# A change to a kernel

A Trainium2 kernel in raw Bass. Each change is traced through the code before it is run; then its result is given, and at the end why.

## The inputs

From the reference program:

~~~python
kernel_name = 'mk_seq_preln_d2_jaxref_r8_71c4a5'
~~~

The reference program's inputs, by name, type and shape:

~~~text
L0_attn_hidden_states: float32 [4, 512, 256]
L0_attn_W_in: float32 [4384, 256]
L0_attn_conv_w: float32 [2304, 4]
L0_attn_conv_b: float32 [2304]
L0_attn_dt_bias: float32 [32]
L0_attn_A_log: float32 [32]
L0_attn_D_param: float32 [32]
L0_attn_norm_w: float32 [2048]
L0_attn_W_out: float32 [256, 2048]
L0_ffn_w1: float32 [704, 256]
L0_ffn_w2: float32 [704, 256]
L0_ffn_w3: float32 [256, 704]
L1_attn_W_qkv: float32 [256, 768]
L1_attn_W_o: float32 [256, 256]
L1_ffn_gate_w: float32 [64, 256]
L1_ffn_e_bias: float32 [64]
L1_ffn_w1: float32 [64, 128, 256]
L1_ffn_w2: float32 [64, 256, 128]
L1_ffn_shared_up_w: float32 [512, 256]
L1_ffn_shared_down_w: float32 [256, 512]
~~~

## The kernel

This version passes the check below. Parts that the changes do not touch are left out, as marked.

~~~python
from contextlib import ExitStack
import numpy as np
import concourse.bass as bass
from concourse import mybir
ALU = mybir.AluOpType
ACT = mybir.ActivationFunctionType
AX = mybir.AxisListType
F32 = mybir.dt.float32
F16 = mybir.dt.float16
BF16 = mybir.dt.bfloat16
U32 = mybir.dt.uint32
P = 128
B, L, D = 4, 512, 256
T = L // P
KD = D // P
NTOK = B * L
H, HP, N = 32, 64, 128
INTER = H * HP
TAPS = 4
XS, BC, CC, DTC = INTER, 2 * INTER, 2 * INTER + N, 2 * INTER + 2 * N
PROJ = DTC + H
CT = (INTER + 2 * N) // P
G = 4
GH = H // G
GF = INTER // G
GK = GF // P
UNITS = T * G
# ... lines 28 to 34 left out
AQ = 4
AGROUPS = [(t, q) for half in range(2) for t in range(T) for q in range(half * 2, half * 2 + 2)]
AUNITS = [(g, t, q * AQ + h, T // (t + 1) or 1) for g, (t, q) in enumerate(AGROUPS)
# ... lines 38 to 41 left out
SH = 512
ST = SH // P
# ... lines 44 to 56 left out
        self.sem, self.step, self.per_row, self.start = sem, step, per_row, start
        self.total = 0
    def inc(self, instruction):
        self.total += 1
        instruction.then_inc(self.sem, self.step)
# ... lines 62 to 64 left out
    def upto(self, k, b=0):
        value = (self.start + k + b * self.per_row) * self.step
        assert value > 0
        return value
# ... lines 69 to 86 left out
def build(nc, a, per_row):
    with ExitStack() as ctx:
        signals = {}
        def sb(name, shape, dt=F32):
            return ctx.enter_context(nc.sbuf_tensor(name, shape, dt))
        def signal(name, step=1, start=0):
            s = Signal(ctx.enter_context(nc.semaphore(name)), step, per_row.get(name, 0), start)
            signals[name] = s
            return s
# ... lines 96 to 101 stand in the diff
        small = {}
        for group, fields in (("consts", CONSTS), ("params", PARAMS)):
            whole = small[group] = sb(group, [P, sum(fields.values())])
            first = 0
            for name, width in fields.items():
                small[name] = whole[:, first:first + width]
                first += width
        convw = small["convw"].rearrange("p (c t) -> p c t", c=CT)
        convb, dtb, expA, dpar, normw = (small[n] for n in ("convb", "dtb", "alog", "dpar", "normw"))
        gw = small["gw"].rearrange("p (k e) -> p k e", k=KD)
        ebias, ident, ones, iota8, iota64 = (small[n] for n in ("ebias", "ident", "ones", "iota8", "iota64"))
        upto_ = small["upto"]
        before = small["before"]
        slot0 = small["slot0"]
        noslot = small["noslot"]
        sum0 = small["sum0"]
        tokid, eps = small["tokid"], small["eps"]
# ... lines 119 to 121 left out
        identb = sb("identb", [P, P], BF16)
# ... lines 123 to 126 left out
        xb = sb("xb", [P, T, D])
# ... lines 128 to 137 left out
        pool_a = joint[:, KD * PROJ:KD * PROJ + T * INTER]
        pool_b = sb("pool_b", [P, T * INTER])
        pool_c = sb("pool_c", [P, 8192])
        def carve(buf, at, n, dt=F32):
            ap = buf[:, at:at + n]
            return ap if dt == F32 else ap.bitcast(dt)
        xdt = [carve(pool_a, i * 2048, 2048).rearrange("p (t f) -> p t f", t=T) for i in range(2)]
        Lx = carve(pool_a, 4096, 1024).rearrange("p (h i) -> p h i", h=GH)
# ... lines 146 to 153 stand in the diff
        sx = carve(pool_b, 6656, GF)
        dbuf = [carve(pool_b, 7168 + i * 512, 512) for i in range(2)]
        szT = [carve(pool_c, i * 2048, 2048).rearrange("p (c n) -> p c n", c=T) for i in range(2)]
        conv = [carve(pool_c, 4096 + i * 512, 512) for i in range(2)]
        xsf = [carve(pool_c, 5120 + i * 512, 512) for i in range(2)]
        gs = [carve(pool_c, 6144 + i * 512, 512) for i in range(2)]
        g2 = carve(pool_c, 7168, 512)
        ssqT = carve(pool_c, 7680, 512)
# ... lines 162 to 164 left out
        v_dt = sb("v_dt", [P, T, H])
        u_dt = sb("u_dt", [P, T, H])
        l_dt = sb("l_dt", [P, T, H])
# ... lines 168 to 176 stand in the diff
        ys_, yo = xn[:, 0:2, :].rearrange("p t n -> p (t n)"), xn[:, 2:4, :].rearrange("p t n -> p (t n)")
        pob = sb("pob", [P, T, D])
        h_hi = carve(pool_c, 0, 512, F16).rearrange("p (k n) -> p k n", k=KD)
        h_lo = carve(pool_c, 512, 512, F16).rearrange("p (k n) -> p k n", k=KD)
        sg = [carve(pool_c, 1024 + i * 512, 512) for i in range(2)]
        hid = [carve(pool_c, 2048 + i * 512, 512) for i in range(2)]
        hh = carve(pool_c, 3072, FT * 256, F16).rearrange("p (f n) -> p f n", f=FT)
        hl = carve(pool_c, 3072 + FT * 256, FT * 256, F16).rearrange("p (f n) -> p f n", f=FT)
        qks = carve(pool_a, 0, AH * L, BF16).rearrange("p (h s n) -> p h s n", s=2, h=AH)
        qs, ks = qks[:, :, 0], qks[:, :, 1]
        parts = [carve(pool_b, i * 1536, 1536, BF16).rearrange("p (s n) -> p s n", s=6) for i in range(2)]
        rest = [carve(pool_b, 3072 + i * L, L) for i in range(2)]
        vt = carve(pool_b, 4096, T * AH * AV).rearrange("p (t h n) -> p t h n", t=T, h=AH)
        pT = [carve(pool_c, at, 512) for at in (0, 512, 1024, 3840, 4352, 4864, 5376, 6144)]
        oT = [carve(pool_c, 3584 + i * P, P) for i in range(2)]
        yat = carve(pool_c, 1536, T * D).rearrange("p (t n) -> p t n", t=T)
        yT = carve(pool_c, 2560, KD * L).rearrange("p (k n) -> p k n", k=KD)
        wq = carve(pool_c, 6144, KD * D).rearrange("p (k n) -> p k n", k=KD)
        wk = carve(pool_c, 6656, KD * D).rearrange("p (k n) -> p k n", k=KD)
        wv = carve(pool_c, 7168, KD * D).rearrange("p (k n) -> p k n", k=KD)
        wo = carve(pool_c, 7680, KD * D).rearrange("p (k n) -> p k n", k=KD)
# ... lines 198 to 232 left out
        in_pool_c = pool_c.shape[1] // (BLOCK_T * D)
        part_sum = [[carve(pool_c, n * BLOCK_T * D, BLOCK_T * D) if n < in_pool_c
# ... lines 235 to 241 left out
        pro_act = signal("pro_act")
# ... lines 243 to 245 left out
        x_loaded = signal("x_loaded", 16)
        late_loaded = signal("late_loaded", 16)
        xnext_loaded = signal("xnext_loaded", 16)
        stored = signal("stored", 16, start=1)
        dstep = signal("dstep")
        settled = signal("settled")
        pstep = signal("pstep")
        ln_stats, ln_rstd, ln_xn, ln_T, ln_done = (signal(n) for n in ("ln_stats", "ln_rstd", "ln_xn", "ln_T", "ln_done"))
        h_lo_done = signal("h_lo_done")
# ... lines 255 to 262 stand in the diff
        g_ready, g_sq, ssq_mm, ssq_read, out_mm, po_read = (signal(n) for n in ("g_ready", "g_sq", "ssq_mm", "ssq_read", "out_mm", "po_read"))
        ms_mm, ms_ready, rms_rstd = signal("ms_mm"), signal("ms_ready"), signal("rms_rstd")
# ... lines 265 to 268 left out
        s_mm, max_done, mp_done, mT_mm, mrow_done, sT_mm, exp_done, pv_mm, oT_done, o_mm, o_done = (
            signal(n) for n in ("s_mm", "max_done", "mp_done", "mT_mm", "mrow_done", "sT_mm", "exp_done", "pv_mm", "oT_done", "o_mm", "o_done"))
        yT_mm, yT_done, wo_mm = (signal(n) for n in ("yT_mm", "yT_done", "wo_mm"))
        lg_mm, sc_ready, su_mm, sr_ready, hs_ready, sd_mm = (signal(n) for n in ("lg_mm", "sc_ready", "su_mm", "sr_ready", "hs_ready", "sd_mm"))
# ... lines 273 to 280 left out
        sums_loaded = [signal(f"sums_loaded{i}", 16) for i in range(BLOCKS)]
        pair_sum, final_sum = signal("pair_sum"), signal("final_sum")
# ... lines 283 to 289 stand in the diff
        VALUES_BEHIND = 2
        of_group = [[n for n, u in enumerate(AUNITS) if u[0] == g] for g in range(len(AGROUPS))]
        for g in range(len(AGROUPS) + 2):
            ahead = of_group[g] if g < len(AGROUPS) else []
            behind = of_group[g - 2] if g >= 2 else []
            turns = max(len(ahead), len(behind))
            for i in range(turns):
                if i < len(ahead):
                    attention_steps.append(("max", ahead[i]))
# ... lines 299 to 302 left out
        for g in range(len(AGROUPS)):
            last = of_group[g][-1] + VALUES_BEHIND
            i = attention_steps.index(("exp", last)) + 1 if last < len(AUNITS) else len(attention_steps)
# ... lines 306 to 321 left out
        def ahead_of(s):
# ... lines 323 to 325 left out
            x, z, turn = ([(kind, g, j) for j in range(GK)] for kind in "xzT")
# ... lines 327 to 330 left out
        for s in range(FIRST, LAST):
            if s == FIRST + 1:
                ring.append(tile_tb)
            for part in ahead_of(s):
                ring += part
# ... lines 336 to 340 left out
        def nth(kind, g, j):
            if kind == "x":
                return 2 + GK * g + j if g >= 0 else j
            return GK * g + j if kind == "z" else GK * g + j
        def decayed(u):
            return u - (u + T - 1) // T
        def grown(u):
# ... lines 348 to 355 stand in the diff
        def tile_count(b, n, t):
            return T * place(b, n) + t + 1
        def pair_count(b, n, p):
            return 2 * place(b, n) + p + 1
        def turned_bank(b, n, p_):
            return pb[3] if (b, n, p_) == (B - 1, 3, 1) else pb[p_]
        def logit_bank(b, p_):
            return pb[2 if p_ is None else 1 + p_]
        def position_bank(b, p_):
            return pb[5 if p_ is None else 1 + p_]
        def up_bank(b, f):
            return pb[f % 2 + (4 if b == B - 1 else 0)]
        def sum_bank(b, p_):
            return pb[p_ + (6 if b == B - 1 else 0)]
        def tiles_of(p_):
            return (0, T) if p_ is None else (2 * p_, 2 * p_ + 2)
        def nth_half(p_):
            return 1 if p_ is None else p_ + 1
        def norm_out(n):
            return {1: pob, 3: xrow}.get(n, xn)
        def norm_in(n):
            return pob if n == 0 else xb
# ... lines 378 to 392 left out
        def _(sp):
            def rows_of(x, b):
                return x.rearrange("b (t p) d -> b p t d", p=P)[b]
            xnext_loaded.inc(sp.dma_start(pob[:, :, :], rows_of(a["x"], 0)))
            for name in ("consts", "params"):
                w_small_loaded.inc(sp.dma_start(small[name][:, :], a[name]))
            for dst, src in ffn_loads:
                w_ffn_loaded.inc(sp.dma_start(dst, src))
            for lo, hi in ((INTER, PROJ), (0, INTER)):
                w_in_loaded[lo == 0].inc(sp.dma_start(win[:, :, lo:hi], a["win"][:, :, lo:hi]))
            w_out_loaded.inc(sp.dma_start(wout[:, :, :], a["wout"]))
            w1v = a["w1m"].rearrange("(h q) p k i -> q p h (k i)", h=2)
            w2v = a["w2m"].rearrange("(h q) i n -> q i h n", h=2)
            def load_weights(group):
                for n in range(PAIRS):
                    if load_group[n] == group:
                        wm_loaded[group].inc(sp.dma_start(w1m[n].rearrange("p e k i -> p e (k i)"), w1v[n]))
                        wm_loaded[group].inc(sp.dma_start(w2m[n], w2v[n]))
            def load_tokens(n):
# ... lines 412 to 420 stand in the diff
                    load_weights(0)
                sp.wait_ge(ln_xn.sem, ln_xn.upto(tile_count(b, 1, T - 1)))
                for dst, src in row_loads:
                    late_loaded.inc(sp.dma_start(dst, src))
                if b + 1 < B:
                    sp.wait_ge(ln_T.sem, ln_T.upto(pair_count(b, 1, 1)))
                    xnext_loaded.inc(sp.dma_start(pob[:, :, :], rows_of(a["x"], b + 1)))
                for half in range(2):
                    sp.wait_ge(part3.sem, part3.upto(2 * half + 2, b))
                    for i, (qp, kp) in enumerate(zip(QPARTS, KPARTS)):
                        r0, kp = BROWS + i * AD, kp + 3
                        stacked[half].inc(sp.dma_start(qks[r0:r0 + AD, half * 8:half * 8 + 8],
                                                       parts[half][:, qp:kp + 1:kp - qp, :]))
            b = B - 1
            sp.wait_ge(out_mm.sem, out_mm.upto(UNITS, b))
            sp.wait_ge(down_mm.sem, down_mm.upto(T, b))
            sp.wait_ge(v_mm.sem, v_mm.upto(T, b))
            load_weights(1)
            sp.wait_ge(pv_mm.sem, pv_mm.upto(len(AGROUPS), b))
            sp.wait_ge(wo_mm.sem, wo_mm.upto(2, b))
            load_weights(2)
            sp.wait_ge(slots_ready.sem, slots_ready.upto(2, b))
            load_weights(3)
            sp.wait_ge(sd_mm.sem, sd_mm.upto(1, b))
            sp.wait_ge(scattered.sem, scattered.upto(T * TOPK * B))
            for n in range(WB):
                load_tokens(n)
            for n in range(WB, PAIRS):
                sp.wait_ge(ys_ready.sem, ys_ready.upto(n - WB + 1))
                sp.wait_ge(target_ready.sem, target_ready.upto(n - WB + 1))
                load_tokens(n)
            for i in range(PAIRS - SETS, PAIRS):
                wait_added(sp, i)
# ... lines 454 to 456 left out
            for g in range(BLOCKS):
                sp.wait_ge(final_sum.sem, g + 1)
                out_stored.inc(sp.dma_start(out[g], part_sum[g][0]))
            sp.wait_ge(out_stored.sem, 16 * BLOCKS)
        @block.scalar
        def _(act):
            sa = nc.scalar
# ... lines 464 to 466 left out
            def at(s, k):
                act.wait_ge(s.sem, s.upto(k, b))
# ... lines 469 to 471 left out
            def warm(func):
                warmed.append(func)
                sa.activation(warm_out[0:1, len(warmed) - 1:len(warmed)], eps[0:1, 0:1], func)
            warmed = []
            def norm_copy(n, p_):
                dst = {1: h_hi, 3: routers[b].xnT}.get(n, xnT)
                act.wait_ge(ln_T.sem, ln_T.upto(pair_count(b, n, p_)))
                ln_done.inc(sa.activation(dst[:, :, p_ * 2 * P:(p_ + 1) * 2 * P], turned_bank(b, n, p_)[:, :].rearrange("p (k n) -> p k n", k=KD), ACT.Copy))
            def step_logs():
                at(dt_abs, 1)
                dt_log.inc(sa.activation(l_dt[:, :, :], u_dt[:, :, :], ACT.Exp, scale=-1.0))
                at(dt_log, 1)
                dt_log.inc(sa.activation(l_dt[:, :, :], l_dt[:, :, :], ACT.Ln, bias=1.0))
            def step_decays():
                at(a_ready, 1)
                dec_ready.inc(sa.activation(X[:, :, 0, :], a_[:, :, :], ACT.Exp))
                at(dec_mm, 1)
# ... lines 489 to 498 stand in the diff
            def tap(tile):
                i = nth(*tile)
# ... lines 501 to 504 left out
                tap3.inc(sa.activation(conv[i % 2], bank_of(tile)[:, :], ACT.Identity, scale=convw[:, ci, 3:4], bias=convb[:, ci:ci + 1]))
            def silu(tile):
# ... lines 507 to 512 left out
                silu_done.inc(sa.activation(dst, conv[i % 2], ACT.Silu))
            def skip_term(tile):
# ... lines 515 to 519 left out
                xD_ready.inc(sa.activation(xD[g % 2][:, :, j * P:(j + 1) * P], xsf[i % 2].rearrange("p (c n) -> p c n", c=T),
# ... lines 521 to 541 left out
            def turned_b():
                at(xT_mm, 1)
                btok_ready.inc(sa.activation(btok[:, :, :], bank_of(tile_tb)[:, :].rearrange("p (t n) -> p t n", t=T), ACT.Copy))
            def squares(w):
# ... lines 546 to 548 left out
                g_sq.inc(sa.activation(g2, gs[w % 2], ACT.Square))
            def read_squares(p_):
                at(ssq_mm, T * (G - 1) + 2 * p_ + 2)
                cols = slice(p_ * 2 * P, (p_ + 1) * 2 * P)
                ssq_read.inc(sa.activation(ssqT[:, cols], pb[5][:, cols], ACT.Copy))
            def mixer_steps():
                for s in range(LAST + 1):
# ... lines 556 to 561 left out
                        turned(tile)
                    for tile in early + late:
                        if tile[0] == "x":
# ... lines 565 to 575 stand in the diff
                            skip_term(tile)
                    for tile in last:
                        turned(tile)
                read_squares(1)
            def ffn():
# ... lines 581 to 583 left out
                for f in range(FT):
# ... lines 585 to 587 left out
                    sig_done.inc(sa.activation(sg[f % 2], pb[2 + f % 2][:, :], ACT.Sigmoid))
                    at(hid_done, f + 1)
                    hh_done.inc(sa.activation(hh[:, f, :], hid[f % 2], ACT.Copy))
            def qkv():
                for p_ in range(2):
                    norm_copy(2, p_)
                for m in range(5):
                    if m < 4:
                        at(qk_mm, m + 1)
                        part1.inc(sa.activation(parts[m // 2][:, m % 2 * 3, :], pb[2 + m][:, :], ACT.Copy, scale=1.0 if m % 2 else AD ** -0.5))
# ... lines 598 to 666 left out
                def m(part, *args):
                    if coming is not None:
                        row(coming)
                        part(*args)
# ... lines 671 to 755 left out
        def _(pe):
            mm = nc.tensor.matmul
            def transpose(out, in_, size=P):
                return nc.tensor.transpose(out, in_, ident[0:size, 0:size])
# ... lines 760 to 762 left out
            def at(s, k):
                pe.wait_ge(s.sem, s.upto(k, b))
# ... lines 765 to 775 left out
            def step_products():
                for t in range(T):
                    for k in range(KD):
                        last = mm(pb[5][:, t * H:(t + 1) * H], xnT[:, k, t * P:(t + 1) * P], win[:, k, DTC:DTC + H],
                                  start=(k == 0), stop=(k == KD - 1))
                dt_mm.inc(last)
            def step_sums():
                at(a_ready, 1)
                for s, m in enumerate((upto_, ones)):
                    last = mm(pb[5][:, 2 * P + s * T * H:2 * P + (s + 1) * T * H], m[:, :], a_[:, :, :].rearrange("p t h -> p (t h)"),
# ... lines 786 to 799 stand in the diff
                    last = mm(pb[3][:, c * P:(c + 1) * P], BT[:, c * P:(c + 1) * P], CTm[:, c * P:(c + 1) * P], start=True, stop=True)
                cb_mm.inc(last)
# ... lines 802 to 812 left out
            def project_in(tile):
                kind, g, j = tile
                bank = take_bank(tile)
                col = (BC, CC)[j] if g < 0 else (XS if kind == "x" else 0) + g * GF + j * P
                for k in range(KD):
                    last = mm(bank[:, :], win[:, k, col:col + P], xnT[:, k, :], start=(k == 0), stop=(k == KD - 1))
                (proj_mm if kind == "x" else gate_mm).inc(last)
            def turn_in(tile):
                _, g, j = tile
                bank = take_bank(tile)
                i = 0 if g < 0 else nth("x", g, j)
                at(silu_done, i + 1)
                src = BT[:, :] if g < 0 else xsf[i % 2]
# ... lines 826 to 850 stand in the diff
                at(xdt_ready, GK * (g + 1))
                if u >= 1:
                    at(yd_read, u)
                for h in range(GH):
                    e, j = h % 2, h // 2
                    last = mm(pb[2][e * HP:(e + 1) * HP, j * P:(j + 1) * P], xdt[g % 2][:, c, h * HP:(h + 1) * HP], M[u % 2][:, h, :],
                              start=True, stop=True)
                yd_mm.inc(last)
            def from_state(u):
                c = u % T
                at(S_ready, grown(u))
                for j in range(GK):
                    last = mm(pb[3][:, j * P:(j + 1) * P], S[:, j * P:(j + 1) * P], CTm[:, c * P:(c + 1) * P], start=True, stop=True)
                yo_mm.inc(last)
            def to_state(u):
                at(xde_ready, grown(u) + 1)
                if u >= 1:
                    at(yo_read, decayed(u + 1))
                ds_mm.inc(mm(pb[3][:, :], btok[:, u % T, :], xde[u % 2], start=True, stop=True))
            def out_part(w):
                c, g = w % T, w // T
                at(g_ready, w + 1)
                for j in range(GK):
                    last = mm(pb[6 + c // 2][:, (c % 2) * D:(c % 2 + 1) * D], gs[w % 2][:, j * P:(j + 1) * P], wout[:, g * GK + j, :],
                              start=(g == 0 and j == 0 and c % 2 == 0), stop=(g == G - 1 and j == GK - 1), skip_group_check=True)
                out_mm.inc(last)
            def sum_squares(w):
# ... lines 878 to 881 left out
                if w == UNITS - 2:
                    at(ssq_read, 1)
                for j in range(GK):
                    last = mm(pb[5][j * 32:(j + 1) * 32, c * P:(c + 1) * P], ones[:, 0:32], g2[:, j * P:(j + 1) * P],
                              start=(g == 0 and c == 0), stop=(g == G - 1), skip_group_check=True)
# ... lines 887 to 893 stand in the diff
                    t = 2 * p_ + i
                    last = mm(pb[p_][:, i:i + 1], ssqT[:, t * P:(t + 1) * P], selcol[:, :], start=True, stop=True)
                ms_mm.inc(last)
# ... lines 897 to 905 stand in the diff
                        within(s)
                        if s % T:
# ... lines 908 to 915 stand in the diff
                    if s < UNITS and s % T < T - 1:
# ... lines 917 to 924 stand in the diff
                        mean_squares(0)
                mean_squares(1)
            def ffn():
# ... lines 928 to 931 left out
                for f in range(FT + 2):
                    if f < FT:
                        for side, w in enumerate((w1q, w2q)):
                            if f >= 2:
                                at(hid_done, f - 1)
                            for k in range(KD):
                                for part in (h_hi, h_lo):
                                    last = mm(pb[2 + 2 * side + f % 2][:, :], w[:, k, f * P:(f + 1) * P], part[:, k, :],
                                              start=(k == 0 and part is h_hi), stop=(k == KD - 1 and part is h_lo))
                            up_mm.inc(last)
                    if f >= 2:
                        at(hh_done, f - 1)
                        at(hl_done, f - 1)
                        for t in range(T):
                            for part in (hh, hl):
# ... lines 947 to 950 left out
            def qkv():
# ... lines 952 to 955 left out
                for m in range(4):
                    half, w = m // 2, (wq, wk)[m % 2]
# ... lines 958 to 988 left out
            def transposed_scores(n):
                g, t, h0, nh = AUNITS[n]
                w = (t + 1) * P
                bank = pb[(2, 3, 6)[n % 3]]
# ... lines 993 to 1002 left out
            def weighted_values(g):
# ... lines 1004 to 1008 left out
                if g == 1 and b + 1 < B:
                    pe.wait_ge(dec_ready.sem, dec_ready.upto(3, b + 1))
# ... lines 1011 to 1057 left out
            def router_logits(p_=None):
                lo, hi = tiles_of(p_)
                pe.wait_ge(ln_done.sem, ln_done.upto(pair_count(b, 3, hi // 2 - 1)))
                for t in range(lo, hi):
                    for k in range(KD):
                        last = mm(logit_bank(b, p_)[:, t * E:(t + 1) * E], routers[b].xnT[:, k, t * P:(t + 1) * P], gw[:, k, :],
                                  start=(k == 0), stop=(k == KD - 1))
                lg_mm.inc(last)
            def shared_up(f):
# ... lines 1067 to 1070 left out
                for k in range(KD):
                    last = mm(up_bank(b, f)[:, :], su[:, k, f * P:(f + 1) * P], routers[b].xnT[:, k, :], start=(k == 0), stop=(k == KD - 1))
                su_mm.inc(last)
            def shared_down(p_):
                if p_ == 0:
                    at(hs_ready, ST)
                for t in range(2 * p_, 2 * p_ + 2):
                    for f in range(ST):
                        last = mm(sum_bank(b, p_)[:, (t % 2) * D:(t % 2 + 1) * D], hs[:, f, t * P:(t + 1) * P], sd[:, f, :],
                                  start=(f == 0), stop=(f == ST - 1))
                if p_ == 1:
                    sd_mm.inc(last)
# ... lines 1083 to 1090 stand in the diff
                    last = mm(out, ones[:, :], cum[:, i, :], start=False, stop=True)
                pos_mm.inc(last)
            def finish():
# ... lines 1094 to 1099 left out
                for f in range(ST):
# ... lines 1101 to 1105 left out
            def between(done, coming):
                def r(part, *args):
                    if done is not None:
                        row(done)
                        part(*args)
                def m(part, *args):
                    if coming is not None:
                        row(coming)
                        part(*args)
# ... lines 1115 to 1118 left out
                m(project_in, tile_c)
                r(norm_T, 3, 0)
                m(project_in, ("x", 0, 0))
# ... lines 1122 to 1127 stand in the diff
                m(turn_in, ("T", 0, 0))
                r(shared_up, 2)
                m(products_bc)
# ... lines 1131 to 1134 left out
                r(shared_down, 0)
                m(turn_in, ("T", 0, 2))
                m(project_in, ("x", 0, 3))
# ... lines 1138 to 1147 stand in the diff
                norm_T(0, p_)
            pe.wait_ge(pro_act.sem, 2)
            pro_pe.inc(mm(pb[7][:, 0:3], ones[:, :], absum, start=True, stop=True))
# ... lines 1151 to 1156 left out
            for r in range(B):
                coming = r + 1 if r + 1 < B else None
# ... lines 1159 to 1162 left out
                if coming is not None:
# ... lines 1164 to 1213 left out
        def _(dve):
# ... lines 1215 to 1218 left out
            def at(s, k):
                dve.wait_ge(s.sem, s.upto(k, b))
# ... lines 1221 to 1223 left out
            def link(ins):
                dstep.inc(ins)
                dve.wait_ge(dstep.sem, dstep.last())
# ... lines 1227 to 1241 left out
            def heads(x, n=GH, width=HP):
                return x.unsqueeze(2).to_broadcast([P, n, width])
            def step_sizes():
                at(dt_mm, 1)
                link(v.tensor_tensor(v_dt[:, :, :], pb[5][:, 0:T * H].rearrange("p (t h) -> p t h", t=T),
                                     dtb[:, :].unsqueeze(1).to_broadcast([P, T, H]), ALU.add))
                dt_abs.inc(v.scalar_tensor_tensor(out=u_dt[:, :, :], in0=v_dt[:, :, :], scalar=-1.0, in1=v_dt[:, :, :],
                                                  op0=ALU.mult, op1=ALU.max))
            def step_exponents():
                at(dt_log, 2)
                link(v.scalar_tensor_tensor(out=dt_[:, :, :], in0=v_dt[:, :, :], scalar=0.0, in1=l_dt[:, :, :], op0=ALU.max, op1=ALU.add))
                a_ready.inc(v.scalar_tensor_tensor(out=a_[:, :, :], in0=dt_[:, :, :], scalar=-1.0,
                                                   in1=expA[:, :].unsqueeze(1).to_broadcast([P, T, H]), op0=ALU.mult, op1=ALU.mult))
            def convolve(tile):
# ... lines 1256 to 1258 left out
                cv, bank = conv[i % 2], bank_of(tile)
                for n in (1, 2, 3):
                    ins = v.scalar_tensor_tensor(out=cv[:, n:L], in0=bank[:, 0:L - n], scalar=convw[:, ci, TAPS - 1 - n:TAPS - n],
                                                 in1=cv[:, n:L], op0=ALU.mult, op1=ALU.add)
                    if n < 3:
                        link(ins)
# ... lines 1265 to 1276 stand in the diff
                at(xD_ready, GK * (g + 1))
                if u >= 1:
                    at(g_ready, u)
# ... lines 1280 to 1287 stand in the diff
                    at(y_sum, decayed(u) + 1)
                else:
                    at(yd_read, u + 1)
                at(gate_done, GK * (g + 1))
# ... lines 1292 to 1294 left out
                g_ready.inc(v.tensor_tensor(gs[u % 2], ys_, szT[g % 2][:, c, :], ALU.mult))
            def grow_state(u):
                at(ds_mm, grown(u) + 1)
                if u % T == 0:
                    S_ready.inc(v.tensor_copy(S, pb[3][:, :]))
                else:
                    at(sx_ready, scaled(u) + 1)
                    S_ready.inc(v.tensor_tensor(S, pb[3][:, :], sx, ALU.add))
            def mean_of_squares(p_):
                at(ms_mm, p_ + 1)
                ms_ready.inc(v.tensor_scalar(msv[:, 2 * p_:2 * p_ + 2], pb[p_][:, 0:2], 1.0 / INTER, EPS, ALU.mult, ALU.add))
            def add_mixer(p_):
                at(rms_rstd, p_ + 1)
                at(out_mm, T * (G - 1) + 2 * p_ + 2)
# ... lines 1309 to 1519 left out
                def m(part, *args):
                    if coming is not None:
                        row(coming)
                        part(*args)
# ... lines 1524 to 1543 left out
            v.memset(power[:, :], -0.5)
            pro_dve.inc(v.memset(cum[:, 0, :], 0.0))
            dve.wait_ge(xnext_loaded.sem, 16)
# ... lines 1547 to 1561 stand in the diff
            v.tensor_copy(maskTb[:, :], masks[:, P:2 * P])
            dve.wait_ge(pro_pe.sem, 1)
            pro_dve.inc(v.tensor_scalar(thr, pb[7][:, 0:3], 1.0 / (FF * D), 1e-8, ALU.mult, ALU.add))
            dve.wait_ge(pro_dve.sem, 3)
            pro_dve.inc(v.tensor_scalar(nthr, thr, -0.5, None, ALU.mult))
            dve.wait_ge(pro_dve.sem, 4)
            pro_dve.inc(v.tensor_scalar(thr, thr, 0.5, None, ALU.mult))
# ... lines 1569 to 1573 left out
            for i in range(3):
                last = v.scalar_tensor_tensor(out=wt[i], in0=wf[i], scalar=thr[:, i:i + 1], in1=low[i], op0=ALU.is_gt, op1=ALU.subtract)
# ... lines 1576 to 1579 left out
            for r in range(B):
                coming = r + 1 if r + 1 < B else None
# ... lines 1582 to 1620 left out
            for g in range(BLOCKS):
# ... lines 1622 to 1626 left out
                pair_sum.inc(v.tensor_tensor(parts_[0], parts_[0], parts_[2], ALU.add))
                dve.wait_ge(pair_sum.sem, pair_sum.last())
                final_sum.inc(v.tensor_tensor(parts_[0], parts_[0], parts_[4], ALU.add))
        @block.gpsimd
        def _(pool):
            p = nc.gpsimd
            b = 0
            def at(s, k):
                pool.wait_ge(s.sem, s.upto(k, b))
# ... lines 1636 to 1638 left out
            def link(ins):
                pstep.inc(ins)
                pool.wait_ge(pstep.sem, pstep.last())
                settle(pool)
            def norm_rstd(n, tiles=range(T)):
                for t in tiles:
                    pool.wait_ge(ln_stats.sem, ln_stats.upto(tile_count(b, n, t)))
                    settle(pool)
                    link(p.tensor_scalar(vare[:, t:t + 1], mv[:, t, 1:2], 1.0, EPS, ALU.mult, ALU.add))
                    ln_rstd.inc(p.tensor_tensor(rstd[:, t:t + 1], vare[:, t:t + 1], power[:, 0:1], ALU.pow))
# ... lines 1649 to 1663 stand in the diff
                                                   xrow[:, t, :], None))
            def chunk_products(u, half):
                c, hs_ = u % T, slice(half * 4, half * 4 + 4)
                at(L_ready, 2 * u + half + 1)
                M_ready.inc(p.tensor_tensor(M[u % 2][:, hs_, :], Lx[:, hs_, :],
                                            cbm[:, c * P:(c + 1) * P].unsqueeze(1).to_broadcast([P, 4, P]), ALU.mult))
            def add_halves(u):
                if u >= 0 and u % T:
                    at(yd_read, u + 1)
                    at(yo_read, decayed(u) + 1)
                    y_sum.inc(p.tensor_tensor(ys_, ys_, yo, ALU.add))
            def mixer_steps(done):
                at(dec_ready, 3)
                at(cbm_ready, 1)
                here = b
                for s in range(-1, UNITS):
                    c, g = s % T, s // T
                    if s >= 0 and 0 < c < T - 1:
                        at(S_ready, grown(s))
                        sx_ready.inc(p.tensor_tensor(by_head(sx), by_head(S),
                                                     dec[:, c * H + g * GH:c * H + (g + 1) * GH].unsqueeze(2).to_broadcast([P, GH, HP]), ALU.mult))
# ... lines 1685 to 1715 left out
            def maxima_parts(g):
# ... lines 1717 to 1724 left out
                link(p.tensor_tensor(mrest[:, :], m, mp[:, :, 0], ALU.subtract))
                link(p.tensor_copy(mp[:, :, 1], mrest[:, :]))
                mp_done.inc(p.tensor_tensor(mp[:, :, 2], mrest[:, :], mp[:, :, 1], ALU.subtract))
# ... lines 1728 to 1732 left out
            pool.wait_ge(x_loaded.sem, 16)
            scattered.inc(pool.dma_start(xslot[1:1 + E * CAP, :].rearrange("(k p) w -> p k w", p=P),
                                         xrow[:, 0:1, :].to_broadcast([P, E * CAP // P, XW])))
            r0 = NTOK
            for i in range(SETS):
                n = (rows // P + SETS - 1 - i) // SETS
# ... lines 1739 to 1745 stand in the diff
                coming = r + 1 if r + 1 < B else None
                row(r)
                mixer_steps(r - 1 if r else None)
# ... lines 1749 to 1751 left out
                if coming is not None:
                    row(coming)
                    norm_rstd(0)
                    row(r)
                for g in range(len(AGROUPS)):
# ... lines 1757 to 1763 stand in the diff
            for p_ in range(2):
                at(slots_ready, p_ + 1)
                at(w_ready, p_ + 1)
# ... lines 1767 to 1769 left out
            pool.wait_ge(stored.sem, stored.upto(B))
            for i in range(-SETS, 0):
                wait_added(pool, i)
            for i in range(PAIRS):
# ... lines 1774 to 1778 left out
                added[i % SETS].inc(p.indirect_dma_start(acc, bass.IndirectOffsetOnAxis(ap=target[i % WB][:, :], axis=0), ys[i % WB], None,
                                                      compute_op=ALU.add))
        return {n: (s.total - s.start) // B for n, s in signals.items()}
def constants():
    r = np.arange(P)
    upto = (r[:, None] <= r[None, :]).astype(np.float32)
# ... lines 1785 to 1855 left out
~~~

## The check

Each version is built for the chip and then run in the instruction-level simulator with its race detector on. The run must end, and the outputs must be finite and agree with the reference within bounds. A version can fail by a data race, a semaphore race, a deadlock, NaN or inf, wrong values, a read of memory that it has not written, or a refusal by the build. The simulator fills memory that was never written with NaN and refuses most reads of bytes that still belong to an earlier tile.

## Change 1, to the kernel above

~~~diff
--- before.py
+++ after.py
@@ -96,6 +96,8 @@
         pb = [ctx.enter_context(nc.psum_tensor(f"bank{i}", [P, 512], F32)) for i in range(8)]
         xslot = nc.dram_tensor("xslot", (1 + E * CAP + T * TOPK * P, XW), F32).ap()
         acc = nc.dram_tensor("acc", (SUMS * (NTOK + CAP), D), F32).ap()
+        dA_rows = nc.dram_tensor("dA_rows", (T, H, P), F32).ap()
+        dec_rows = nc.dram_tensor("dec_rows", (T, 2, H // 2, P), F32).ap()
         joint = sb("joint", [P, KD * PROJ + T * INTER])
         win = joint[:, 0:KD * PROJ].rearrange("p (k n) -> p k n", k=KD)
         wout = sb("wout", [P, INTER // P, D])
@@ -146,8 +148,6 @@
         M = [carve(pool_a, 5120 + i * 1024, 1024).rearrange("p (h i) -> p h i", h=GH) for i in range(2)]
         cbm = carve(pool_a, 7168, L)
         X = carve(pool_c, 6656, 2 * T * H).rearrange("p (t q h) -> p t q h", t=T, q=2)
-        xrest = carve(pool_c, 6912, 2 * T * H).rearrange("p (t q h) -> p t q h", t=T, q=2)
-        dparts = carve(pool_c, 7168, 3 * T * H, BF16).rearrange("p (t q s h) -> p t q s h", t=T, q=2, s=3)
         xD = [carve(pool_b, i * 2048, 2048).rearrange("p (c n) -> p c n", c=T) for i in range(2)]
         xde = [carve(pool_b, 5120 + i * 512, 512) for i in range(2)]
         S = carve(pool_b, 6144, GF)
@@ -168,9 +168,9 @@
         dt_ = sb("dt_", [P, T, H])
         a_ = sb("a_", [P, T, H])
         dec = sb("dec", [P, T * H])
-        rowsT = sb("rowsT", [3 * H, 2 * T, P], BF16)
-        ident3 = sb("ident3", [3 * H, H], BF16)
-        identrep = sb("identrep", [P, 4, P])
+        rowsT = sb("rowsT", [2 * H, T * P])
+        dA_late = sb("dA_late", [P, 4 * P])
+        dA = [[carve(pool_a, 7680, 4 * P), dA_late[:, :]], [carve(pool_b, 4096 + i * 4 * P, 4 * P) for i in range(2)]]
         dcol = sb("dcol", [P, INTER // P])
         selcol = sb("selcol", [P, 1])
         quant = sb("quant", [P, 9])
@@ -255,8 +255,11 @@
         dt_mm, dt_abs, dt_log, a_ready, dec_mm, dec_ready = (signal(n) for n in ("dt_mm", "dt_abs", "dt_log", "a_ready", "dec_mm", "dec_ready"))
         proj_mm, tap3, conv_done, silu_done, gate_mm, gate_done, xT_mm, xdt_ready, xD_ready = (
             signal(n) for n in ("proj_mm", "tap3", "conv_done", "silu_done", "gate_mm", "gate_done", "xT_mm", "xdt_ready", "xD_ready"))
-        dp_ready, rowsT_mm, rows_ready, cb_mm, cbm_ready = (signal(n) for n in ("dp_ready", "rowsT_mm", "rows_ready", "cb_mm", "cbm_ready"))
-        bc_mm, L_ready, M_ready, dbuf_ready = (signal(n) for n in ("bc_mm", "L_ready", "M_ready", "dbuf_ready"))
+        dA_first, rowsT_mm, rows_ready, ident_mm, cb_mm, cbm_ready = (
+            signal(n) for n in ("dA_first", "rowsT_mm", "rows_ready", "ident_mm", "cb_mm", "cbm_ready"))
+        L_ready, M_ready = signal("L_ready"), signal("M_ready")
+        rows_stored = signal("rows_stored", 16)
+        dA_loaded, dec_loaded = ([signal(f"{n}{i}", 16) for i in range(2)] for n in ("dA_loaded", "dec_loaded"))
         xde_ready, sx_ready, btok_ready = (signal(n) for n in ("xde_ready", "sx_ready", "btok_ready"))
         yd_mm, yo_mm, ds_mm, yd_read, yo_read, S_ready = (signal(n) for n in ("yd_mm", "yo_mm", "ds_mm", "yd_read", "yo_read", "S_ready"))
         y_sum = signal("y_sum")
@@ -283,7 +286,7 @@
         out_stored = signal("out_stored", 16)
         PRO_DVE = 7
         block = ctx.enter_context(nc.Block())
-        rowsT_wide = rowsT[:, 0:4, :].rearrange("p n i -> p (n i)")
+        unread = small["consts"][:, 0:2 * P].bitcast(BF16)
         def settle(eng):
             eng.sem_inc(settled.sem, 1)
         attention_steps = []
@@ -348,8 +351,10 @@
             return u - u // T
         def scaled(u):
             return 2 * (u // T) + min(max(u % T - 1, 0), 2)
-        def bc_count(u, part):
-            return 2 * u + decayed(u) + part + 1
+        def nth_dA(u):
+            return 2 * (u // 2 + 1)
+        def nth_dec(u):
+            return 2 * (decayed(u) // 2 + 1)
         down_bank = (0, 6, 7, 1)
         def place(b, n):
             return (0 if b == 0 else 4 * b - 1) if n == 0 else 4 * b + (n if n < 3 else 4 if b + 1 < B else 3)
@@ -412,9 +417,48 @@
                 for h in range(2):
                     r0 = 1 + (h * PAIRS + n) * CAP
                     xd_loaded[n % WB].inc(sp.dma_start(xd[n % WB][h * CAP:(h + 1) * CAP, :], xslot[r0:r0 + CAP, :]))
+            def store_rows(b):
+                if b > 0:
+                    for i in range(2):
+                        sp.wait_ge(dA_loaded[i].sem, dA_loaded[i].upto(UNITS, b - 1))
+                        sp.wait_ge(dec_loaded[i].sem, dec_loaded[i].upto(UNITS - G, b - 1))
+                sp.wait_ge(rows_ready.sem, rows_ready.upto(1, b))
+                rows_stored.inc(sp.dma_start(dA_rows.rearrange("t h k -> h t k"), rowsT[0:H, :].rearrange("h (t k) -> h t k", t=T)))
+                for e in range(2):
+                    rows_stored.inc(sp.dma_start(dec_rows[:, e].rearrange("t h k -> h t k"),
+                                                 rowsT[H + e:2 * H:2, :].rearrange("h (t k) -> h t k", t=T)))
+                sp.wait_ge(rows_stored.sem, rows_stored.upto(3, b))
+            def load_dA(b, u):
+                c, g = u % T, u // T
+                if u >= 2:
+                    sp.wait_ge(L_ready.sem, L_ready.upto(2 * (u - 2) + 2, b))
+                elif b > 0 and u == 0:
+                    sp.wait_ge(sT_mm.sem, sT_mm.upto(len(AUNITS), b - 1))
+                elif b > 0:
+                    sp.wait_ge(hs_ready.sem, hs_ready.upto(ST, b - 1))
+                else:
+                    sp.wait_ge(pro_act.sem, 2)
+                for half in range(2):
+                    h = g * GH + half * 4
+                    dA_loaded[u % 2].inc(sp.dma_start(dA[u % 2][half], dA_rows[c:c + 1, h:h + 4, :].rearrange("o h k -> o (h k)").to_broadcast([P, 4 * P])))
+            def load_dec(b, u):
+                c, g, n = u % T, u // T, decayed(u)
+                if n >= 2:
+                    sp.wait_ge(yo_read.sem, yo_read.upto(n - 1, b))
+                elif b > 0:
+                    sp.wait_ge(sd_mm.sem, sd_mm.upto(1, b - 1))
+                for e in range(2):
+                    dec_loaded[n % 2].inc(sp.dma_start(dbuf[n % 2][e * HP:(e + 1) * HP, :],
+                                                       dec_rows[c:c + 1, e, g * GK:(g + 1) * GK, :].rearrange("o h k -> o (h k)").to_broadcast([HP, GK * P])))
             for b in range(B):
-                sp.wait_ge(stored.sem, stored.upto(0, b))
-                x_loaded.inc(sp.dma_start(xb[:, :, :], rows_of(a["x"], b)))
+                store_rows(b)
+                for u in range(UNITS):
+                    load_dA(b, u)
+                    if u % T:
+                        load_dec(b, u)
+                    if u == T:
+                        sp.wait_ge(stored.sem, stored.upto(0, b))
+                        x_loaded.inc(sp.dma_start(xb[:, :, :], rows_of(a["x"], b)))
                 if b + 1 == B:
                     sp.wait_ge(proj_mm.sem, proj_mm.upto(CT, b))
                     sp.wait_ge(gate_mm.sem, gate_mm.upto(INTER // P, b))
@@ -489,10 +533,8 @@
                 dec_ready.inc(sa.activation(X[:, :, 1, :], pb[5][:, 2 * P:2 * P + T * H].rearrange("p (t h) -> p t h", t=T), ACT.Exp))
                 dec_ready.inc(sa.activation(dec[:, :], pb[5][:, 2 * P + T * H:2 * P + 2 * T * H], ACT.Exp))
             def read_rows():
-                for half in range(2):
-                    at(rowsT_mm, half + 1)
-                    rows_ready.inc(sa.activation(rowsT[:, half * 4:half * 4 + 4, :].rearrange("p n i -> p (n i)"),
-                                                 pb[4 + half][0:3 * H, :], ACT.Copy))
+                at(rowsT_mm, 1)
+                rows_ready.inc(sa.activation(rowsT[:, :], pb[4][0:2 * H, :], ACT.Copy))
             def read_products_bc():
                 at(cb_mm, 1)
                 cbm_ready.inc(sa.activation(cbm, pb[3][:, :], ACT.Copy))
@@ -565,11 +607,6 @@
                             tap(tile)
                         else:
                             gate(tile)
-                    if s + 1 < UNITS and (s + 1) % T:
-                        at(bc_mm, bc_count(s + 1, 2))
-                        if s >= 2:
-                            at(yo_read, decayed(s))
-                        dbuf_ready.inc(sa.activation(dbuf[(s + 1) % 2], pb[4][:, :], ACT.Copy))
                     for tile in early + late:
                         if tile[0] == "x":
                             silu(tile)
@@ -786,14 +823,16 @@
                               start=True, stop=True)
                 dec_mm.inc(last)
             def step_rows():
-                at(dp_ready, 1)
+                at(dA_first, 1)
                 at(dec_ready, 3)
                 for t in range(T):
-                    for q in range(2):
-                        last = mm(pb[4 + t // 2][0:3 * H, ((t % 2) * 2 + q) * P:((t % 2) * 2 + q + 1) * P],
-                                  dparts[:, t, q].rearrange("p s h -> p (s h)"), identb[:, :], start=True, stop=True)
-                    if t % 2:
-                        rowsT_mm.inc(last)
+                    last = transpose(pb[4][0:2 * H, t * P:(t + 1) * P], X[:, t].rearrange("p q h -> p (q h)"))
+                rowsT_mm.inc(last)
+            def unit_matrices():
+                at(rows_ready, 1)
+                for i in range(4):
+                    last = mm(pb[4][:, i * P:(i + 1) * P], identb[:, :], identb[:, :], start=True, stop=True)
+                ident_mm.inc(last)
             def products_bc():
                 at(silu_done, 2)
                 for c in range(T):
@@ -826,25 +865,6 @@
                 for t in range(T):
                     last = transpose(bank[:, t * P:(t + 1) * P], src[:, t * P:(t + 1) * P])
                 xT_mm.inc(last)
-            def broadcast(u, part):
-                c, g = u % T, u // T
-                if part == 0:
-                    if u == 0:
-                        at(rows_ready, 2)
-                    else:
-                        at(L_ready, 2 * u)
-                        if u % T != 1:
-                            at(dbuf_ready, decayed(u))
-                else:
-                    at(L_ready, 2 * u + part)
-                for i in range(4 if part < 2 else GH):
-                    w = ident3[:, g * GH + part % 2 * 4 + i:g * GH + part % 2 * 4 + i + 1]
-                    if part < 2:
-                        last = mm(pb[4][:, i * P:(i + 1) * P], w.to_broadcast([3 * H, P]), rowsT[:, 2 * c, :], start=True, stop=True)
-                    else:
-                        last = mm(pb[4][i % 2 * HP:(i % 2 + 1) * HP, i // 2 * P:(i // 2 + 1) * P], w.to_broadcast([3 * H, HP]),
-                                  rowsT[:, 2 * c + 1, :], start=True, stop=True)
-                bc_mm.inc(last)
             def within(u):
                 c, g = u % T, u // T
                 at(M_ready, 2 * u + 2)
@@ -887,7 +907,7 @@
                 ssq_mm.inc(last)
             def stay_awake(times, bank):
                 for _ in range(times):
-                    mm(bank[:, :], identb[0:3 * H, :], rowsT_wide, start=True, stop=True)
+                    mm(bank[:, :], identb[:, :], unread, start=True, stop=True)
             def mean_squares(p_):
                 at(ssq_read, p_ + 1)
                 for i in range(2):
@@ -897,9 +917,6 @@
             def mixer_steps():
                 for s in range(LAST + 1):
                     first, early, late, last_ = ahead_of(s)
-                    ahead = s + 1 < UNITS
-                    if ahead:
-                        broadcast(s + 1, 0)
                     for tile in first:
                         turn_in(tile)
                     if s < UNITS:
@@ -908,8 +925,6 @@
                             from_state(s)
                     for tile in early:
                         project_in(tile)
-                    if ahead:
-                        broadcast(s + 1, 1)
                     if s >= 1:
                         out_part(s - 1)
                         sum_squares(s - 1)
@@ -917,8 +932,6 @@
                         to_state(s)
                     for tile in late:
                         project_in(tile)
-                    if ahead and (s + 1) % T:
-                        broadcast(s + 1, 2)
                     for tile in last_:
                         turn_in(tile)
                     if s == LAST - 1:
@@ -1083,8 +1096,6 @@
             def positions(coming, p_=None):
                 lo, hi = tiles_of(p_)
                 at(cum_ready, nth_half(p_))
-                if coming is not None:
-                    pe.wait_ge(rows_ready.sem, rows_ready.upto(2, coming))
                 for i in range(lo, hi):
                     out = position_bank(b, p_)[:, i * E:(i + 1) * E]
                     mm(out, before[:, :], routers[b].sel[:, i, :], start=True, stop=False)
@@ -1122,6 +1133,7 @@
                 r(norm_T, 3, 1)
                 r(router_logits)
                 m(project_in, ("x", 0, 1))
+                m(unit_matrices)
                 m(turn_in, tile_tb)
                 r(shared_up, 0)
                 r(shared_up, 1)
@@ -1138,10 +1150,8 @@
                 r(shared_down, 1)
                 m(project_in, ("z", 0, 1))
                 r(positions, coming)
-                m(broadcast, 0, 0)
                 m(turn_in, ("T", 0, 3))
                 m(project_in, ("z", 0, 2))
-                m(broadcast, 0, 1)
                 m(project_in, ("z", 0, 3))
             pe.wait_ge(w_small_loaded.sem, 32)
             for p_ in range(2):
@@ -1265,12 +1275,15 @@
                     else:
                         conv_done.inc(ins)
             def decays(u, half):
-                at(bc_mm, bc_count(u, half))
-                if u >= 1:
-                    at(M_ready, 2 * u)
-                    at(xde_ready, grown(u))
-                L_ready.inc(v.tensor_tensor_scan(Lx[:, half * 4:half * 4 + 4, :].rearrange("p h i -> p (h i)"), pb[4][:, :],
-                                                 identrep[:, :, :].rearrange("p h i -> p (h i)"), 0.0, ALU.mult, ALU.add))
+                if u == 0:
+                    at(ident_mm, 1)
+                if half == 0:
+                    at(dA_loaded[u % 2], nth_dA(u))
+                    if u >= 1:
+                        at(M_ready, 2 * u)
+                        at(xde_ready, grown(u))
+                L_ready.inc(v.tensor_tensor_scan(Lx[:, half * 4:half * 4 + 4, :].rearrange("p h i -> p (h i)"), dA[u % 2][half],
+                                                 pb[4][:, :], 0.0, ALU.mult, ALU.add))
             def halves_of_y(u):
                 c, g = u % T, u // T
                 at(yd_mm, u + 1)
@@ -1280,8 +1293,8 @@
                 yd_read.inc(v.tensor_tensor(ys_, pb[2][:, :], xD[g % 2][:, c, :], ALU.add))
                 if c > 0:
                     at(yo_mm, decayed(u) + 1)
-                    at(dbuf_ready, decayed(u) + 1)
-                    yo_read.inc(v.tensor_tensor(yo, pb[3][:, :], dbuf[u % 2], ALU.mult))
+                    at(dec_loaded[decayed(u) % 2], nth_dec(u))
+                    yo_read.inc(v.tensor_tensor(yo, pb[3][:, :], dbuf[decayed(u) % 2], ALU.mult))
             def gated(u):
                 c, g = u % T, u // T
                 if c > 0:
@@ -1547,15 +1560,12 @@
             norm(0)
             v.memset(xrow[:, 0, 0:XW - 1], 0.0)
             v.tensor_copy(identb[:, :], ident[:, :])
-            v.tensor_copy(identrep[:, :, :], ident[:, :].unsqueeze(1).to_broadcast([P, 4, P]))
             v.tensor_copy(xrow[:, 0, XW - 1:XW], small["empty"])
             for i in range(SETS):
                 v.tensor_scalar(sum_at[:, i:i + 1], sum0[:, 0:1], float(2 * i * (NTOK + CAP)), None, ALU.add)
             for e in range(2):
                 v.tensor_copy(dcol[e * HP:(e + 1) * HP, :], dpar[e * HP:(e + 1) * HP, e:H:2])
-            v.tensor_reduce(selcol[:, :], ident[:, 0:P:32], AX.X, ALU.add)
-            for i in range(3):
-                last = v.tensor_copy(ident3[i * H:(i + 1) * H, :], ident[i * H:(i + 1) * H, i * H:(i + 1) * H])
+            last = v.tensor_reduce(selcol[:, :], ident[:, 0:P:32], AX.X, ALU.add)
             pro_dve.inc(last)
             dve.wait_ge(w_ffn_loaded.sem, 16 * len(ffn_loads))
             v.tensor_copy(maskb[:, :], masks[:, 0:P])
@@ -1649,15 +1659,10 @@
                     pool.wait_ge(ln_rstd.sem, ln_rstd.last())
             def by_head(x):
                 return x.rearrange("p (h w) -> p h w", h=GH)
-            def step_parts():
-                at(dec_ready, 2)
+            def first_dA():
+                at(dec_ready, 1)
                 settle(pool)
-                link(p.memset(X[0:1, :, 0, :], 0.0))
-                link(p.tensor_copy(dparts[:, :, :, 0, :], X))
-                link(p.tensor_tensor(xrest, X, dparts[:, :, :, 0, :], ALU.subtract))
-                link(p.tensor_copy(dparts[:, :, :, 1, :], xrest))
-                dp_ready.inc(p.tensor_tensor(dparts[:, :, :, 2, :], xrest, dparts[:, :, :, 1, :], ALU.subtract))
-                at(dp_ready, 1)
+                dA_first.inc(p.memset(X[0:1, :, 0, :], 0.0))
             def scatter(t, k):
                 settle(pool)
                 scattered.inc(p.indirect_dma_start(xslot, bass.IndirectOffsetOnAxis(ap=slots[:, t, k:k + 1], axis=0),
@@ -1739,7 +1744,7 @@
                 added[i].inc(pool.dma_start(acc[r0:r0 + n * P, :].rearrange("(k p) w -> p k w", p=P),
                                             xrow[:, 0:1, 0:D].to_broadcast([P, n, D])))
                 r0 += n * P
-            step_parts()
+            first_dA()
             pool.wait_ge(w_out_loaded.sem, 16)
             pro_pool.inc(p.tensor_tensor(wout[:, :, :], wout[:, :, :], normw[:, :].unsqueeze(2).to_broadcast([P, INTER // P, D]), ALU.mult))
             for r in range(B):
@@ -1757,7 +1762,7 @@
                     maxima_parts(g)
                     if g == 3 and coming is not None:
                         row(coming)
-                        step_parts()
+                        first_dA()
                         row(r)
                 norm_rstd(3)
             at(scattered, 0)
~~~

### Trace

1. The hunks in order.
   - DRAM: adds `dA_rows` (T,H,P) and `dec_rows` (T,2,H/2,P).
   - Carves: drops `xrest` and `dparts` from pool_c.
   - Tensors: `rowsT` becomes fp32 [64, 512]; `ident3` and `identrep` go; `dA_late` and the `dA` views come, over pool_a 7680..8192 and pool_b 4096..5120.
   - Signals: `dp_ready`, `bc_mm`, `dbuf_ready` go; `dA_first`, `ident_mm`, `rows_stored`, `dA_loaded[2]`, `dec_loaded[2]` come.
   - `unread` replaces `rowsT_wide`; `nth_dA` and `nth_dec` replace `bc_count`.
   - SP: `store_rows`, `load_dA`, `load_dec`; the `x_loaded` DMA moves into the unit loop, at `u == T`.
   - ACT: `read_rows` becomes one copy from pb[4]; the `dbuf` copy goes.
   - PE: `step_rows` becomes transposes; `unit_matrices` is new; `broadcast` and its calls go; `positions` loses a wait.
   - DVE: `decays` scans `dA` against pb[4]; `halves_of_y` waits `dec_loaded`; the prologue copies shrink.
   - Pool: `step_parts` becomes `first_dA`, at the same two call places.

2. Space. `rowsT` was 8 * 128 * 2 = 2048 bytes per partition and is now 512 * 4 = 2048. `ident3` (64) and `identrep` (2048) go, `dA_late` (2048) comes. The net is 64 bytes less, so no refusal for space follows from these tensors.

3. Do the new carves overlap live mixer buffers? In pool_a, `cbm` ends at 7168 + 512 = 7680 and pool_a holds T * INTER = 8192 columns, so 7680..8192 fits after it. In pool_b, `xD` ends at 4096 and `xde` starts at 5120, so 4096..5120 lies between. `qks` covers pool_a during attention; `load_dA` for u = 0 and b > 0 waits `sT_mm.upto(len(AUNITS), b - 1)`. `vt` starts at 4096 in pool_b; u = 1 waits `hs_ready` of the previous row. Where `hs` and its helpers live is left out, so that ordering cannot be closed completely from the print.

4. Counts on the new loads. Each unit makes two DMAs on `dA_loaded[u % 2]`. Unit 0 needs `nth_dA(0)` = 2, unit 1 needs 2, unit 8 needs 10, unit 15 needs 16. Per row each semaphore gets 8 * 2 = 16, which is UNITS. For `dec_loaded`, 12 units divide into 6 per semaphore, 12 counts, which is UNITS - G = 12. The last one, u = 15, has `decayed` = 11, parity 1, and `nth_dec` = 12. A later pair on the same semaphore is issued only after `L_ready` of u - 2 or `yo_read` of n - 2, so two generations do not mix. The counts close.

5. Operand rules. `transpose(pb[4][0:2 * H, ...], X[:, t]...)` takes fp32 [128, 64] to [64, 128], four of them filling 512 columns of one bank. The scan has one SBUF input and one PSUM input; the Trainium skill's PSUM page allows a VectorE instruction at most one tensor input from PSUM, so this is legal. `ident_mm` is produced after `at(rows_ready, 1)`, so overwriting pb[4] follows ACT's copy out of it. `unread` gives the first columns of `consts`, viewed as bf16, to `stay_awake`; which bank consumes that is left out.

6. DRAM ordering. `store_rows` issues three stores and waits `rows_stored.upto(3, b)`, that is 48 for row 0, before any load. That is the full count which the Trainium skill's DMA page requires. For b > 0 the loads of the previous row are waited before the store. This closes.

7. What does the move of the `x_loaded` DMA do? Previously SP's row loop began with `sp.wait_ge(stored.sem, stored.upto(0, b))` and then `x_loaded.inc(...)`. With start=1, `upto(0, 0)` is (0 + 1) * 16 = 16. Now row 0 begins with `store_rows(0)`. That skips the b > 0 block and stops at `sp.wait_ge(rows_ready.sem, rows_ready.upto(1, b))`, value 1. After it come `load_dA(0, 0)`, units 1 to 3, `load_dA(0, 4)` and `load_dec` if `4 % T`, which is zero. Only then is x loaded.

8. Who waits for x in the prologue? Pool has, at the body's top indentation and unchanged, `pool.wait_ge(x_loaded.sem, 16)`. Below it come the `xslot` fill, the `acc` fills, and then `first_dA()`. Question: does anything on the path to SP's `rows_ready` need Pool to get beyond that wait?

9. Following the chain backwards for row 0.
   - SP needs `rows_ready` = 1, incremented by ACT in `read_rows` after `at(rowsT_mm, 1)`.
   - `rowsT_mm` is incremented by PE in `step_rows` after `at(dA_first, 1)`.
   - `dA_first` is incremented only by Pool's `dA_first.inc(p.memset(X[0:1, :, 0, :], 0.0))`, inside `first_dA`.
   - The first `first_dA()` call on Pool's queue stands after `pool.wait_ge(x_loaded.sem, 16)`. The other is reached at `g == 3` of the attention, later still.
   - `x_loaded` reaches 16 only by the DMA at `u == T` in SP's loop, after `store_rows(0)` has passed.
   So SP waits on ACT, ACT on PE, PE on Pool, and Pool on SP.

10. Can another increment break the ring? The one printed `x_loaded.inc` is in SP's row loop. SP's prologue loads x of row 0 into `pob` under `xnext_loaded`, a different semaphore. The left-out lines between SP's prologue and the loop are none in number beyond those in the diff, and the diff shows both the removal and the sole replacement. Other engines have omitted lines, but the old code's load of xb for row 0 was this one, and no hunk adds a second. Sequencers run each queue in order, so Pool cannot reach `first_dA` around the wait.

11. Would the old code have had the same ring? There x was issued first in the loop, depending only on `stored` at 16, an initial mark. Pool then passed and `step_parts` ran. The ring is therefore new to this change.

12. A second place even without Pool's wait: `load_dA(0, 2)` waits `L_ready.upto(2)`, and `load_dA(0, 4)` waits `L_ready.upto(6)`. These need the mixer in progress, so x could not load before it started in any case. That strengthens step 9.

13. Remaining places. `decays` half 1 drops a repeated `M_ready` wait that half 0 has already met on the same DVE queue. `positions` loses a wait that protected pb[5] from the old second rows bank, and the new `step_rows` writes only pb[4]. Neither is met before the ring.

14. Weighing. The ring of steps 7 to 10 is certain on every schedule and lies in row 0, before the first mixer unit. The reuse of pool_b in step 3 is only an open point for later rows. The forecast is that the run stops with SP at `rows_ready`, PE at `dA_first` and Pool at `x_loaded`.

Verdict before the run: it deadlocks (chance of passing: 4 in 100).

### Result

The version deadlocked.

~~~text
DeadlockException: Deadlock detected!
simulate(): machine quiescent with 21 timeline(s) still parked — deadlock:
  core 0 I-11489: parked on SemWait { wait: SyncWait { sync_type: semaphore, id: 129, ant_name: Some("tap3"), wait_mode: sem_ge_imm, wait_value: Some(2), wait_reg: None }, receive_overhead_ns: 7 }
  core 0 I-15441: parked on SemWait { wait: SyncWait { sync_type: semaphore, id: 109, ant_name: Some("x_loaded"), wait_mode: sem_ge_imm, wait_value: Some(16), wait_reg: None }, receive_overhead_ns: 8 }
  core 0 I-3875: parked on SemWait { wait: SyncWait { sync_type: semaphore, id: 137, ant_name: Some("dA_first"), wait_mode: sem_ge_imm, wait_value: Some(1), wait_reg: None }, receive_overhead_ns: 12 }
[cut]
~~~

## Trying a fix

Step 9 found it: the message's `x_loaded` wait for 16 is Pool's, `dA_first` for 1 is PE's. The `tap3` wait for 2 is likely DVE downstream; the rest is cut. Step 12 rules out moving only `first_dA`, so row 0's x load must precede `store_rows(0)`.

~~~diff
--- before.py
+++ after.py
@@ -452,4 +452,7 @@
                                                        dec_rows[c:c + 1, e, g * GK:(g + 1) * GK, :].rearrange("o h k -> o (h k)").to_broadcast([HP, GK * P])))
             for b in range(B):
+                if b == 0:
+                    sp.wait_ge(stored.sem, stored.upto(0, b))
+                    x_loaded.inc(sp.dma_start(xb[:, :, :], rows_of(a["x"], b)))
                 store_rows(b)
                 for u in range(UNITS):
@@ -457,5 +460,5 @@
                     if u % T:
                         load_dec(b, u)
-                    if u == T:
+                    if b > 0 and u == T:
                         sp.wait_ge(stored.sem, stored.upto(0, b))
                         x_loaded.inc(sp.dma_start(xb[:, :, :], rows_of(a["x"], b)))
~~~

Row 0's load again depends only on the initial mark of `stored`, so Pool passes 16 and reaches `first_dA`. Each row still makes one `x_loaded` increment, and later rows keep the load at `u == T`. No tensor or space changes. The remaining risk is a second fault hidden behind the ring, chiefly reuse of the `dA` and `dbuf` carves across rows, whose other users are partly left out. Chance of passing: 77 in 100.

The patched version passed the check.

The run confirms that loading x for row 0 ahead of `store_rows(0)` cures the ring; the patched version was not run on a chip. It gives up the later position for row 0 alone. "must precede `store_rows(0)`" is too strong: it holds only while SP issues that load and Pool's wait stays where it is; moving that wait was not tried. The "initial mark of `stored`" rests on left-out lines.

## Why change 1 failed

No engine can pass a wait whose only increment stands behind that engine's own later work. The rule comes from the code: each queue runs in order, and the wait on Pool's queue stands above both `first_dA()` and `mixer_steps`. Before the change, SP loaded x first in its row loop, so that wait needed nothing from the mixer.

The kernel would be expected to hang on a chip too: the Trainium skill's page on debugging hangs lists unsatisfiable semaphore waits as a cause of hangs (not run).

The trace in hindsight. Steps 7 to 9 decided it, and they hold.

Recounted: `rows_stored` 3 * 16 = 48, `nth_dA(15)` = 16, `nth_dec(15)` = 12, `load_dA(0, 4)` waits `L_ready` at 6.

Step 12 leaves out its link to Pool: `decays(2)` waits `M_ready` at 4, which `chunk_products` on Pool increments; its calls are left out, presumably in `mixer_steps`, below the wait for x. Without Pool's wait, the late load would close no printed ring, so step 12 is no second fault.

Step 11's "an initial mark" for `stored` rests on left-out lines, as do the places where `step_rows` and `read_rows` are called. Step 14's SP at `rows_ready` is not in the uncut part of the message.

No second fault was named. Step 3 left the pool_b reuse open, and step 5 the bank that consumes `unread`; the patched version keeps both, which settles them for the simulator, not for the chip.

To carry over. When a DMA is moved later in an issuing queue, list every wait on its semaphore, prologue waits of other engines included. Check that none of them precedes work which the DMA's new predecessors need.
